# A change to a kernel

A Trainium2 kernel in raw Bass. Each change is traced through the code before it is run; then its result is given, and at the end why.

## The inputs

From the reference program:

~~~python
kernel_name = 'mk_vit_tower_postln_d1_tok_img1024_r4_bcb6dd'
~~~

The reference program's inputs, by name, type and shape:

~~~text
x: float32 [16, 3, 96, 96]
L0_tok_W: float32 [256, 768]
L0_tok_b: float32 [256]
L0_tok_cls_token: float32 [1, 1, 256]
L0_tok_pos_embedding: float32 [1, 37, 256]
L0_attn_ln1_g: float32 [256]
L0_attn_ln1_b: float32 [256]
L0_attn_ln2_g: float32 [256]
L0_attn_ln2_b: float32 [256]
L0_attn_q_U: float32 [256, 16, 48]
L0_attn_q_V: float32 [16, 48, 16]
L0_attn_q_b: float32 [16, 16]
L0_attn_k_U: float32 [256, 16, 48]
L0_attn_k_V: float32 [16, 48, 16]
L0_attn_k_b: float32 [16, 16]
L0_attn_v_U: float32 [256, 16, 48]
L0_attn_v_V: float32 [16, 48, 16]
L0_attn_v_b: float32 [16, 16]
L0_attn_out_U: float32 [256, 192]
L0_attn_out_V: float32 [192, 256]
L0_attn_out_b: float32 [256]
L0_attn_fc1_U: float32 [256, 128]
L0_attn_fc1_V: float32 [128, 1024]
L0_attn_fc1_b: float32 [1024]
L0_attn_fc2_U: float32 [1024, 128]
L0_attn_fc2_V: float32 [128, 256]
L0_attn_fc2_b: float32 [256]
L0_ffn_gate_w: float32 [15, 256]
L0_ffn_fc1_w: float32 [15, 512, 256]
L0_ffn_fc1_b: float32 [15, 512]
L0_ffn_geglu_mult: float32 [15, 256]
L0_ffn_fc2_w: float32 [15, 256, 256]
L0_ffn_fc2_b: float32 [15, 256]
L0_ffn_s_fc1_w: float32 [1024, 256]
L0_ffn_s_fc1_b: float32 [1024]
L0_ffn_s_geglu_mult: float32 [512]
L0_ffn_s_fc2_w: float32 [256, 512]
L0_ffn_s_fc2_b: float32 [256]
~~~

## The kernel

This version passes the check below. Parts that the changes do not touch are left out, as marked.

~~~python
from contextlib import ExitStack
import numpy as np
import concourse.bass as bass
from concourse import mybir
F32 = mybir.dt.float32
BF16 = mybir.dt.bfloat16
I32 = mybir.dt.int32
U32 = mybir.dt.uint32
ACT = mybir.ActivationFunctionType
ALU = mybir.AluOpType
AX = mybir.AxisListType
P = 128
B, CH, IMG, PATCH = 16, 3, 96, 16
NPATCH = (IMG // PATCH) ** 2
S = NPATCH + 1
T = B * S
NH = 2
HB = B // NH
HT = T // NH
HP = HB * NPATCH
D = 256
DC = D // P
KP = CH * PATCH * PATCH // P
EC = 256 + B * NPATCH
H, DH, R = 16, 16, 48
HC = P // DH
DV = DH + 1
RB = HC * R // P
COMPOSE = ((0, 0), (1, 0), (2, 1), (3, 2), (1, 1), (2, 2))
HR = HC // 2
# ... lines 31 to 33 left out
FIC = FI // P
E, TOPK, F, FS = 15, 3, 256, 512
NS = FS // F
NE = NS + E
FC = F // P
W1C, W2C = DC * 2 * F, FC * D
WC = W1C + W2C
# ... lines 41 to 46 left out
QROWS = QB + S
PSLOT = (1, 2, 4, 5, 0, 3)
TT = 5
LAST = T - (TT - 1) * P
# ... lines 51 to 57 left out
SUM_BANK = (6, 7, 5, 4, 3)
# ... lines 59 to 62 left out
TM = 64
# ... lines 64 to 75 stand in the diff
EARLY = 8
_v = 0
def _col(n):
    global _v
    _v += n
    return _v - n
C_TOKB, C_POS, C_CLS = _col(DC), _col(DC * S), _col(DC)
C_LN1G, C_LN1B, C_LN2G, C_LN2B = _col(DC), _col(DC), _col(DC), _col(DC)
C_QB, C_KB, C_VB = _col(DC), _col(DC), _col(DC)
C_FC1B, C_RES = _col(FIC), _col(2 * DC)
NVEC = _v
_v = 0
C_ID, C_BLK, C_GRP, C_CAUS, C_ROWS, C_HEAD = _col(P), _col(HR), _col(DC * G3), _col(S), _col(RB * 4), _col(H)
NCST = _v
_v = 0
C_TRI, C_IOTA, C_TILE, C_128E, C_CA = _col(P), _col(P), _col(NTT), _col(E), _col(E)
C_VALID, C_RESET, C_INV = _col(TT * E), _col(TT * E), _col(TOPK * TT)
# ... lines 93 to 98 stand in the diff
    ctx = ExitStack()
    with ctx:
        def sb(name, shape, dt=F32):
            return ctx.enter_context(nc.sbuf_tensor(name, shape, dt))
        def sem(name):
            return ctx.enter_context(nc.semaphore(name))
        emb_mem = sb("embed_sb", [P, KP * EC])
        emb = emb_mem[:, :].rearrange("p (k n) -> p k n", k=KP)
        tw_sb, pt_sb = emb[:, :, 0:D], emb[:, :, D:EC]
        pt_mem, tw_mem = emb_mem[:, 0:KP * B * NPATCH], emb_mem[:, KP * B * NPATCH:KP * EC]
        vec = sb("vec_sb", [P, NVEC])
        cst = sb("cst_sb", [P, NCST])
        ident = cst[:, C_ID:C_ID + P]
        ones_t = sb("ones_t", [P, P])
        ones_d = ones_t[:, :]
        spr = sb("spr", [P, NQ * P])
        eps_t = sb("eps_t", [P, 1])
        warm_t = sb("warm_t", [P, WARMS])
# ... lines 117 to 123 stand in the diff
        cT = cT_mem[:, :].rearrange("p (c t) -> p c t", c=DC)
        h1_mem = sb("h1", [P, DC * T])
        h1 = h1_mem[:, :].rearrange("p (c t) -> p c t", c=DC)
        hs = sb("hs", [P, DC, T])
        hs_mem = hs[:, :, :].rearrange("p c t -> p (c t)")
        wres = sb("wres", [P, E * WC])
# ... lines 130 to 144 left out
        fac_mem = sb("fac_mem", [P, ROWS_AHEAD * 2 * F])
# ... lines 146 to 148 left out
        ov_sb = fac_mem[0:RO, 5 * D:7 * D].rearrange("p (i d) -> p i d", i=2)
        wo = sb("wo", [P, DC, D])
# ... lines 151 to 158 stand in the diff
        sd = sb("ln_sd", [P, NH, QT])
        rs = sb("ln_rs", [P, NH, QT])
# ... lines 161 to 189 left out
        mult = sb("mult", [P, E * FC])
        rte = sb("rte", [P, NRTE])
        tri_bf = sb("tri_bf", [P, P], BF16)
        ones_bf = sb("ones_bf", [P, P], BF16)
        zrow = sb("zrow", [P, D])
# ... lines 195 to 201 left out
        picked = sb("picked", [P, 2, TOPK * TT])
# ... lines 203 to 206 left out
        start_t = sb("start_t", [P, TOPK * TT])
        place = sb("place", [P, 2, TOPK * TT])
# ... lines 209 to 215 stand in the diff
        moments = sb("moments", [P, TT, 2])
        dev = sb("dev", [P, 3, TT])
        hm = pt_mem[:, 0:FIC * HT].rearrange("p (f t) -> p f t", f=FIC)
        z1 = tw_mem[:, 0:T].rearrange("p (n t) -> p n t", n=NH)
# ... lines 220 to 229 stand in the diff
        gel = h0_mem[:, 0:2 * HT].rearrange("p (j t) -> p j t", j=2)
# ... lines 231 to 237 stand in the diff
        h3_mem = h3[:, :, :].rearrange("p c t -> p (c t)")
        copy_w1 = [stage_mem[:, 0:W1C], stage_mem[:, WC:WC + W1C], pt_mem[:, NXG * D:NXG * D + W1C],
# ... lines 240 to 246 stand in the diff
            return wres[:, bass.ds(e * WC + W1C + f * D, D)]
        def column(i):
# ... lines 249 to 254 stand in the diff
        ld_mlp = sem("ld_mlp")
        ld_sh = [sem(f"ld_sh{e}") for e in range(NS)]
# ... lines 257 to 263 stand in the diff
        init_done, tri_done = sem("init_done"), sem("tri_done")
        emb_mm, emb_done = sem("emb_mm"), sem("emb_done")
# ... lines 266 to 271 left out
        op_mm, op_done = sem("op_mm"), sem("op_done")
        sum_done = sem("sum_done")
        z1_mm, z1_done, hm_mm, hm_done = sem("z1_mm"), sem("z1_done"), sem("hm_mm"), sem("hm_done")
        z2_mm, z2_done, mo_mm, mo_done = sem("z2_mm"), sem("z2_done"), sem("mo_mm"), sem("mo_done")
        lg_mm, gt, top_done = sem("lg_mm"), sem("gate_chain"), sem("top_done")
        gt_exp = sem("gate_exp")
        g_mm, x_mm, gel_done, t1_done = sem("g_mm"), sem("x_mm"), sem("gel_done"), sem("t1_done")
        y_mm, y_done = sem("y_mm"), sem("y_done")
        scaled, scaled_a = sem("scaled"), sem("scaled_act")
# ... lines 281 to 287 stand in the diff
        own_done, tab_mm, tab_out, idx_done = sem("own_done"), sem("tab_mm"), sem("tab_out"), sem("idx_done")
        xt_mm, xt_done, f1_mm, ge_done, a_done = (sem(n) for n in ("xt_mm", "xt_done", "f1_mm", "ge_done", "a_done"))
        at_mm, at_done, y2_mm, ys_done = sem("at_mm"), sem("at_done"), sem("y2_mm"), sem("ys_done")
        fin_mm, fin_st, fin, fin_sd, fin_rs, fin_out = (
            sem(n) for n in ("fin_mm", "fin_st", "fin", "fin_sd", "fin_rs", "fin_out"))
# ... lines 293 to 299 left out
                self.aff = sem(name + "_aff") if "aff" in steps else None
# ... lines 301 to 307 stand in the diff
        def mm(o, w, x, start=True, stop=True):
            return nc.tensor.matmul(o, w, x, start=start, stop=stop)
# ... lines 310 to 330 left out
        def less_first(pool, e):
# ... lines 332 to 334 left out
            for c in range(DC):
                nc.gpsimd.tensor_tensor(w1(e, c), w1(e, c), row, ALU.subtract).then_inc(less_done, 1)
        def all_scaled(eng):
            eng.wait_ge(scaled, FC * (NS + MULT_POOL))
            eng.wait_ge(scaled_a, FC * (E - MULT_POOL))
        def rows_written(eng):
            for j in range(NYS):
# ... lines 342 to 356 stand in the diff
            sp.dma_start(fac_mem[:, 0:3 * DC * RB * DH], vrows).then_inc(ld_vr, 16)
# ... lines 358 to 397 left out
            def store_rows(lo, hi):
                full = min(hi, TT - 1)
                sp.dma_start(x_dram[lo * P:full * P, :].rearrange("(t p) d -> p t d", p=P),
                             rows_st[:, lo:full]).then_inc(st_x, 16)
            sp.wait_ge(xr_out, 1)
            store_rows(0, 2)
            sp.wait_ge(xr_out, 2)
            store_rows(2, 4)
            sp.wait_ge(xr_out, 3)
            sp.dma_start(x_dram[(TT - 1) * P:T, :], rows_st[0:LAST, TT - 1]).then_inc(st_x, 16)
            sp.wait_ge(less_done, DC * E)
            sp.dma_start(wres[0:1, :].rearrange("p (e n) -> p e n", e=E)[:, :, 0:2 * F],
                         bias1.rearrange("(o e) n -> o e n", o=1)).then_inc(ld_rte, 16)
            sp.wait_ge(comb_done, 2)
# ... lines 412 to 415 left out
            sp.dma_start(comb17[:, :], comb_dram[:, 0:T]).then_inc(ld_c17, 16)
            sp.wait_ge(own_done, 1)
            all_scaled(sp)
            for k in range(NCOPY):
                e = sp.value_load(owner_i[0:1, NT + k:NT + k + 1], min_val=0, max_val=E - 1)
                sp.wait_ge(f1_mm, 2 * k + 1)
# ... lines 422 to 433 stand in the diff
            sp.wait_ge(st_out, 16 * TT)
        @block.gpsimd
        def _(pool):
# ... lines 437 to 539 left out
            for i in range(NT - 4, NT):
# ... lines 541 to 549 stand in the diff
                nc.scalar.activation(sd[:, n], ps[:, ln.banks[n], VAR:VAR + QT], ACT.Sqrt,
                                     bias=eps_t[:, 0:1]).then_inc(ln.sd, 1)
            def warm(function):
                i = next(warms)
                nc.scalar.activation(warm_t[:, i:i + 1], eps_t[:, 0:1], function)
            warms = iter(range(WARMS))
            def affine_act(ln, n, gamma, beta, chunks=(0, 1)):
                for c in chunks:
                    act.wait_ge(ln.out, DC * n + c + 1)
                    nc.scalar.activation(xn[:, c, n * HT:(n + 1) * HT], sq[:, n, c], ACT.Identity,
                                         bias=vec[:, beta + c:beta + c + 1],
                                         scale=vec[:, gamma + c:gamma + c + 1]).then_inc(ln.aff, 1)
# ... lines 562 to 569 stand in the diff
                act.wait_ge(wt_mm, i + 1)
                nc.scalar.activation(wqkv[:, i].rearrange("p c d -> p (c d)"), ps[:, i, :], ACT.Copy) \
# ... lines 572 to 645 left out
            def mlp_gelu(g):
                f = g % FIC
                act.wait_ge(hm_mm, g + 1)
                nc.scalar.activation(hm[:, f], ps[:, HM_BANK + g % 2, 0:HT], ACT.Gelu_apprx_tanh,
                                     bias=vec[:, C_FC1B + f:C_FC1B + f + 1]).then_inc(hm_done, 1)
            for g in range(NH * FIC):
                mlp_gelu(g)
# ... lines 653 to 663 stand in the diff
# ... lines 664 to 670 left out
            def unit(k, u, e, n):
# ... lines 672 to 675 left out
                nc.scalar.activation(gel[:, j], ps[:, 4 + 2 * j, 0:HT], ACT.Gelu,
                                     bias=stage[:, e, WC + j:WC + j + 1]).then_inc(gel_done, 1)
                if k in (1, 2, 3):
                    rows_out(k - 1)
                if 3 <= k < 7:
                    for e in range(MULT_MLP + 2 * (k - 3), MULT_MLP + 2 * (k - 2)):
                        for f in range(FC):
                            expert_mult(e, f)
# ... lines 684 to 690 stand in the diff
                    act.wait_ge(f1_mm, i - 1)
                nc.scalar.activation(xT[:, i % 2].rearrange("p c s -> p (c s)"),
                                     ps[:, 6 + i % 2, 0:D], ACT.Copy).then_inc(xt_done, 1)
            def gate(i):
# ... lines 695 to 697 left out
                nc.scalar.activation(gel_r[:, i % 2], ps[:, 4 + i % 2, F:2 * F], ACT.Gelu).then_inc(ge_done, 1)
            def tile_out(i):
                act.wait_ge(y2_mm, i + 1)
# ... lines 701 to 734 stand in the diff
                    last_out(t - 1)
        @block.vector
        def _(dve):
            nc.vector.memset(fill[:, :], 0.0).then_inc(init_done, 1)
            nc.vector.memset(eps_t[:, :], EPS).then_inc(init_done, 1)
            nc.vector.memset(spr[:, :], 0.0).then_inc(spread_done, 1)
            nc.vector.memset(ones_d, 1.0 / D).then_inc(spread_done, 1)
# ... lines 742 to 747 stand in the diff
            nc.vector.memset(ones_bf[:, :], 1.0).then_inc(init_done, 1)
# ... lines 749 to 754 stand in the diff
            nc.vector.tensor_copy(caus_bf[:, :].rearrange("p (h s) -> p h s", h=HC),
# ... lines 756 to 788 stand in the diff
                dve.wait_ge(ld_mlp, 96)
                nc.vector.tensor_reduce(w_sum[:, 2:3], f2v[:, :], AX.X, ALU.add).then_inc(w_cen, 1)
                dve.wait_ge(w_cen, 1)
# ... lines 792 to 826 left out
            def scale(ln, n, src):
                dve.wait_ge(ln.bc, n + 1)
                for c in range(DC):
                    nc.vector.tensor_tensor(by_bank(sq[:, n, c]), by_bank(src[:, c]), spread_out(ln, n),
                                            ALU.mult).then_inc(ln.out, 1)
# ... lines 832 to 840 stand in the diff
            scale(ln1, 0, xc[:, 0])
            inverse_std(ln1, 1)
# ... lines 843 to 1062 left out
            def groups_hot():
                dve.wait_ge(rt, 21)
                nc.vector.tensor_tensor(hot_tile[:, :, :], place[:, 0].unsqueeze(2).to_broadcast([P, nq, NT]),
                                        rte[:, C_TILE_TM:C_TILE_TM + NT].unsqueeze(1).to_broadcast([P, nq, NT]),
                                        ALU.is_equal).then_inc(rt, 1)
# ... lines 1068 to 1074 stand in the diff
            def places_hot(k):
# ... lines 1076 to 1079 left out
            def owners():
                upto = over[:, 2]
# ... lines 1082 to 1108 stand in the diff
                    select()
# ... lines 1110 to 1134 left out
            def add_input(n):
                for c in range(DC):
                    dve.wait_ge(y_mm, 2 * FC * NS - 4 * (1 - n))
                    nc.vector.tensor_tensor(hs[:, c, n * HT:(n + 1) * HT], ps[:, 2 * n + c, 0:HT],
                                            h3[:, c, n * HT:(n + 1) * HT], ALU.add).then_inc(y_done, 1)
            add_input(0)
# ... lines 1141 to 1149 stand in the diff
                if i >= 2:
# ... lines 1151 to 1156 stand in the diff
                for i in range(max(j - 2, 0), j):
                    gated_in(i)
                if j == 0:
                    softmax_end()
# ... lines 1161 to 1179 stand in the diff
                    nc.vector.tensor_scalar(rows_st[0:rows, t], ps[0:rows, SUM_BANK[t], 0:D], moments[0:rows, t, 0:1],
                                            dev[0:rows, 1, t:t + 1], ALU.subtract, ALU.mult).then_inc(last_done, 1)
# ... lines 1182 to 1187 left out
        def _(pe):
# ... lines 1189 to 1202 stand in the diff
                    pe.wait_ge(ln.sq, DC * n + c + 1)
# ... lines 1204 to 1206 left out
                last.then_inc(ln.var, 1)
# ... lines 1208 to 1229 left out
                last.then_inc(wt_mm, 1)
# ... lines 1231 to 1237 stand in the diff
                                  pt_sb[:, k, n * HP:(n + 1) * HP], k == 0, k == KP - 1)
# ... lines 1239 to 1247 stand in the diff
            var(ln1, 1)
# ... lines 1249 to 1294 left out
            pe.wait_ge(ln1.aff, 2)
            for g in range(6):
# ... lines 1297 to 1303 stand in the diff
                for k in range(2):
# ... lines 1305 to 1307 left out
            pe.wait_ge(ln1.aff, 4)
# ... lines 1309 to 1456 left out
            def slot_table():
                for q in range(TOPK * TT):
# ... lines 1459 to 1466 stand in the diff
                j = u % 2
                pe.wait_ge(t1_done, k + 1)
                if k % 4 == 0:
                    pe.wait_ge(scaled, FC * NS)
                for c in range(DC):
                    last = mm(ps[:, 2 * n + c, 0:HT], stage[:, e, W1C + j * D + c * P:W1C + j * D + (c + 1) * P],
                              a_sh[:, u], k % 4 == 0, k % 4 == 3)
                last.then_inc(y_mm, 1)
            def unit(k, u, e, n):
# ... lines 1476 to 1504 left out
                if k == 6:
                    pe.wait_ge(idx_done, 1)
                    pe.wait_ge(tab_out, 2)
# ... lines 1508 to 1510 left out
                if k >= 2:
# ... lines 1512 to 1520 stand in the diff
                    last = nc.tensor.transpose(ps[:, 6 + i % 2, c * P:(c + 1) * P], xg[:, i % NXG, c * P:(c + 1) * P], ident)
                last.then_inc(xt_mm, 1)
            lower = {}
            def lower_expert(i):
                at = column(i)
                lower[i] = pe.value_load(owner_i[0:1, at:at + 1], min_val=0, max_val=E - 1)
# ... lines 1527 to 1547 left out
            def gated_transposed(i):
                pe.wait_ge(a_done, i + 1)
                if i == 0:
                    pe.wait_ge(y_done, NH * DC)
# ... lines 1552 to 1558 stand in the diff
# ... lines 1559 to 1566 left out
# ... lines 1567 to 1578 stand in the diff
# ... lines 1579 to 1584 left out
            for t in range(TT):
                rows = P if t < TT - 1 else LAST
                o = ps[0:rows, SUM_BANK[t], 0:D]
# ... lines 1588 to 1602 stand in the diff
    a = a.reshape((a.shape[0] // P, P) + a.shape[1:])
    return np.ascontiguousarray(np.moveaxis(a, 0, 1))
def kernel(**inputs):
# ... lines 1606 to 1614 left out
    cols = [_features(a["tok_b"]), _features(a["tok_pos_embedding"][0]), _features(a["tok_cls_token"][0, 0]),
            _features(a["attn_ln1_g"]), _features(a["attn_ln1_b"]), _features(a["attn_ln2_g"]),
            _features(a["attn_ln2_b"]), _features(a["attn_q_b"].reshape(H, DH)[heads].reshape(D)),
            _features(a["attn_k_b"].reshape(H, DH)[heads].reshape(D)),
            _features(a["attn_v_b"].reshape(D)), _features(a["attn_fc1_b"]),
            np.stack([_features(a["attn_out_b"]), _features(a["attn_fc2_b"])], axis=2)]
# ... lines 1621 to 1624 left out
    rows = ((P * block + p[:, :, None]) // R == 2 * block + np.arange(4)).reshape(P, RB * 4)
# ... lines 1626 to 1649 left out
    mult = np.concatenate([a["ffn_s_geglu_mult"].reshape(NS, F), a["ffn_geglu_mult"]])
# ... lines 1651 to 1658 left out
    arrays["mults"] = np.concatenate([columns(mult[e]) for e in range(NS, NE)], axis=1)
# ... lines 1660 to 1671 stand in the diff
# ... lines 1672 to 1675 left out
    y_dram = nc.dram_tensor("y_dram", (YROWS, D), F32, kind="Internal").ap()
# ... lines 1677 to 1679 left out
~~~

## The check

Each version is built for the chip and then run in the instruction-level simulator with its race detector on. The run must end, and the outputs must be finite and agree with the reference within bounds. A version can fail by a data race, a semaphore race, a deadlock, NaN or inf, wrong values, a read of memory that it has not written, or a refusal by the build. The simulator fills memory that was never written with NaN and refuses most reads of bytes that still belong to an earlier tile.

## Change 1, to the kernel above

~~~diff
--- before.py
+++ after.py
@@ -64,12 +64,20 @@
 PT = P // TM
 NT = ((T * TOPK - E) // TM + E + PT - 1) // PT
 NTT = NT * PT
-YROWS = NT * P + TOPK * T
+SUMS = 32
+PC = P // SUMS
+KS = TOPK * SUMS
+NSUM = (T + SUMS - 1) // SUMS
+SUM_LAST = T - (NSUM - 1) * SUMS
+YC = PC * (TT - 1)
+YROWS = NT * P + P * YC
+TILES_OUT = (0, 1, 2, 4, 3)
 NCOPY = NT - E
 NOVER = NTT - E
-RT_END = 27
+RT_END = 28
 NXG = 6
 NYS = 4
+NAR = 4
 ROWS_AHEAD = 4
 LESS_TO = (3, 6, 10, E)
 MULT_POOL, MULT_MLP = 5, 7
@@ -93,6 +101,7 @@
 C_PLACE, C_FIRST = _col(1), _col(TOPK * TT)
 C_DST, C_DUMP = _col(TOPK * TT), _col(NT)
 C_TILE_TM = _col(NT)
+C_COL = _col(TOPK * TT)
 NRTE = _v
 def vit_tower_kernel(nc, embed, vecs, csts, vrows, ut, out_u, out_v, fc1_u, fc1_v, fc2_u, fc2_v,
                      gate, shared, experts, mults, bias1, rtes, b2, out, comb_dram, x_dram, y_dram):
@@ -117,7 +126,6 @@
         ident_bf = sb("ident_bf", [P, S], BF16)
         caus_bf = sb("caus_bf", [P, HC * S], BF16)
         h0_mem = sb("h0", [P, DC * T])
-        h0 = h0_mem[:, :].rearrange("p (c t) -> p c t", c=DC)
         xn_mem = sb("xn", [P, DC * T])
         xn = xn_mem[:, :].rearrange("p (c t) -> p c t", c=DC)
         cT_mem = sb("cT", [P, DC * T])
@@ -151,8 +159,10 @@
         ln_mem = sb("ln_mem", [P, 2 * DC * T])
         xc, sq = (ln_mem[:, i * DC * T:(i + 1) * DC * T].rearrange("p (n c t) -> p n c t", n=NH, c=DC)
                   for i in range(2))
-        res_b = sb("res_b", [P, DC, 2])
         w_sum = sb("w_sum", [P, 3])
+        tw_sum = sb("tw_sum", [P, KP])
+        place_b = sb("place_b", [P, DC, S + 2])
+        res_b = place_b[:, :, S:S + 2]
         z_b = sb("z_b", [P, 1])
         nw = sb("nw", [P, 3, QT])
         nw_i = sb("nw_i", [P, QT], I32)
@@ -209,7 +219,7 @@
         upper = sb("upper", [P, TOPK * TT])
         owner_f = sb("owner_f", [P, NOVER])
         owner_i = sb("owner_i", [P, NOVER], I32)
-        tab = sb("tab", [P, 2, NT])
+        tab = sb("tab", [P, 3, NT])
         gather_i = sb("gather_i", [P, NT], U32)
         dest_i = sb("dest_i", [P, NT], U32)
         stats = sb("stats", [P, TT, 6])
@@ -220,10 +230,14 @@
         z2 = tw_mem[:, T:2 * T].rearrange("p (n t) -> p n t", n=NH)
         xg = pt_mem[:, 0:NXG * D].rearrange("p (i d) -> p i d", i=NXG)
         hot = pt_mem[:, NXG * D:NXG * D + TOPK * TT * P // 2].bitcast(BF16).rearrange("p (q s) -> p q s", q=TOPK * TT)
-        hot_mem = tw_mem[:, 0:TOPK * TT * 4 * NT // 2].bitcast(BF16)
-        hot_val = hot_mem[:, 0:TOPK * TT * 3 * NT].rearrange("p (q v i) -> p q v i", q=TOPK * TT, v=3)
-        hot_tile = hot_mem[:, TOPK * TT * 3 * NT:].rearrange("p (q i) -> p q i", q=TOPK * TT)
-        diag = emb_mem[:, NXG * D + WC:NXG * D + WC + TOPK * TT * P].rearrange("p (q s) -> p q s", q=TOPK * TT)
+        hot_mem = tw_mem[:, 0:(TOPK * TT * 5 * NT + 1) // 2].bitcast(BF16)
+        hot_val = hot_mem[:, 0:TOPK * TT * 4 * NT].rearrange("p (q v i) -> p q v i", q=TOPK * TT, v=4)
+        hot_tile = hot_mem[:, TOPK * TT * 4 * NT:TOPK * TT * 5 * NT].rearrange("p (q i) -> p q i", q=TOPK * TT)
+        mix_at = NXG * D + WC
+        mix_end = mix_at + PC * (TT - 1) * SUMS
+        mix = emb_mem[0:KS, mix_at:mix_end].rearrange("p (j t s) -> p j t s", j=PC, t=TT - 1)
+        mix_last = emb_mem[KS:P, mix_end:mix_end + PC * TOPK * SUMS].rearrange("p (j k s) -> p j k s", j=PC, k=TOPK)
+        y_sums = y_dram[NT * P:YROWS, :].rearrange("(p c) d -> p c d", p=P)
         owner_at = NXG * D + TOPK * TT * P // 2
         owner = pt_mem[:, owner_at:owner_at + NOVER * E].rearrange("p (i e) -> p i e", e=E)
         a_sh = xn_mem[:, 0:4 * HT].rearrange("p (u t) -> p u t", u=4)
@@ -231,7 +245,7 @@
         xT = cT_mem[:, 0:2 * D].rearrange("p (a c s) -> p a c s", a=2, c=DC)
         aT = cT_mem[:, 2 * D:4 * D].rearrange("p (a f s) -> p a f s", a=2, f=FC)
         gel_r = h1_mem[:, 0:2 * F].rearrange("p (a f) -> p a f", a=2)
-        a_r = h1_mem[:, 2 * F:4 * F].rearrange("p (a f) -> p a f", a=2)
+        a_r = fac_mem[:, 0:NAR * F].rearrange("p (a f) -> p a f", a=NAR)
         rows_st = ln_mem[:, 0:TT * D].rearrange("p (t d) -> p t d", t=TT)
         ys = ln_mem[:, TT * D:(TT + NYS) * D].rearrange("p (i d) -> p i d", i=NYS)
         f2u_mem = f2u[:, :, :].rearrange("p f r -> p (f r)")
@@ -240,7 +254,7 @@
                    f1v[:, 0:W1C], xn_mem[:, 0:W1C], h0_mem[:, 0:W1C]]
         copy_w2 = [stage_mem[:, W1C:WC], stage_mem[:, WC + W1C:2 * WC], pt_mem[:, NXG * D + W1C:NXG * D + WC],
                    f2u_mem[:, 0:W2C], f2u_mem[:, W2C:2 * W2C], h3_mem[:, 0:W2C]]
-        yr = wres[:, 0:TT * TOPK * D].rearrange("p (t k d) -> p t k d", t=TT, k=TOPK)
+        yr = wres[:, 0:YC * D].rearrange("p (c d) -> p c d", c=YC)
         def w1(e, c):
             return wres[:, bass.ds(e * WC + c * 2 * F, 2 * F)]
         def w2(e, f):
@@ -249,6 +263,7 @@
             return (i + NCOPY) % NT
         ps = ctx.enter_context(nc.psum_tensor("ps", [P, 8, 512], F32))
         ld_emb = [sem(f"ld_emb{k}") for k in range(KP)]
+        ld_pt = sem("ld_pt")
         ld_cst, ld_vec, ld_out = sem("ld_cst"), sem("ld_vec"), sem("ld_out_w")
         ld_qkv = [sem(f"ld_qkv{i}") for i in range(3)]
         ld_vr, vx_done, spread_done = sem("ld_vr"), sem("vx_done"), sem("spread_done")
@@ -257,7 +272,7 @@
         ld_w = [sem(f"ld_w{j}") for j in range(EARLY // 2)]
         ld_rte = sem("ld_rte")
         ld_xg = [sem(f"ld_xg{j}") for j in range(NXG)]
-        ld_y = [sem(f"ld_y{t}") for t in range(TT)]
+        ld_y = [sem(f"ld_y{t}") for t in range(TT - 1)]
         ld_c17, ld_copy = sem("ld_c17"), sem("ld_copy")
         st_comb, st_out, st_x = sem("st_comb"), sem("st_out"), sem("st_x")
         st_y = [sem(f"st_y{j}") for j in range(NYS)]
@@ -281,7 +296,7 @@
         ld_row = [sem(f"ld_row{j}") for j in range(ROWS_AHEAD)]
         less_done = sem("less_done")
         xr_mm, xr_out = sem("xr_mm"), sem("xr_out")
-        diag_done, last_done = sem("diag_done"), sem("last_done")
+        mix_done, last_done = sem("mix_done"), sem("last_done")
         mask_done, pos_mm, comb_done, rt, hot_done, pick_done = (
             sem(n) for n in ("mask_done", "pos_mm", "comb_done", "route", "hot_done", "pick_done"))
         rt_init = sem("route_init")
@@ -301,7 +316,7 @@
         ln1, ln2, ln3 = (
             Norm("ln1", 4, 6, steps=("out", "aff")), Norm("ln2", 0, 0, steps=("out",)), Norm("ln3", 0, 2, steps=("aff",)))
         f1u_done, nw_done = sem("f1u_done"), sem("nw_done")
-        mean_mm, centred_h0, w_cen = (sem(n) for n in ("mean_mm", "centred_h0", "w_cen"))
+        mean_mm, place_done, tw_cen, w_cen = (sem(n) for n in ("mean_mm", "place_done", "tw_cen", "w_cen"))
         VAR = 384
         def half(t, n):
             return t[:, :, n * HT:(n + 1) * HT]
@@ -342,15 +357,16 @@
                 eng.wait_ge(st_y[j], 16 * ((NT - 1 - j) // NYS + 1))
             eng.wait_ge(y2_mm, NT)
         def read_rows(eng, t):
-            rows = P if t < TT - 1 else LAST
-            at = NT * P + t * P * TOPK
-            eng.dma_start(yr[0:rows, t], y_dram[at:at + rows * TOPK, :].rearrange("(r k) d -> r k d", k=TOPK)) \
-                .then_inc(ld_y[t], 16)
+            cols = slice(PC * t, PC * (t + 1))
+            rows = P if PC * t < TOPK * (NSUM - YC) else KS
+            eng.dma_start(yr[0:rows, cols], y_sums[0:rows, cols]).then_inc(ld_y[t], 16)
         PROJ_BANK = (4, 5, 6, 7, 0, 1, 4, 5, 6, 7, 4, 5)
         block = ctx.enter_context(nc.Block())
         @block.sync
         def _(sp):
-            for k in range(KP):
+            sp.dma_start(tw_sb[:, 0], embed[:, 0, 0:D]).then_inc(ld_emb[0], 16)
+            sp.dma_start(pt_sb[:, 0], embed[:, 0, D:EC]).then_inc(ld_pt, 16)
+            for k in range(1, KP):
                 sp.dma_start(emb[:, k], embed[:, k]).then_inc(ld_emb[k], 16)
             sp.dma_start(vec[:, :], vecs).then_inc(ld_vec, 16)
             sp.dma_start(cst[:, :], csts).then_inc(ld_cst, 16)
@@ -422,12 +438,12 @@
                 sp.dma_start(copy_w1[k], wres[:, bass.ds(e * WC, W1C)]).then_inc(ld_copy, 16)
                 sp.dma_start(copy_w2[k], wres[:, bass.ds(e * WC + W1C, W2C)]).then_inc(ld_copy, 16)
             rows_written(sp)
-            for t in range(TT):
+            for t in range(TT - 1):
                 read_rows(nc.sync, t)
-            for t in range(TT):
+            for i, t in enumerate(TILES_OUT):
                 rows = P if t < TT - 1 else LAST
-                if t < TT - 1:
-                    sp.wait_ge(fin_out, t + 1)
+                if i < TT - 1:
+                    sp.wait_ge(fin_out, i + 1)
                 else:
                     sp.wait_ge(last_done, 1)
                 sp.dma_start(out[t * P:t * P + rows, :], rows_st[0:rows, t]).then_inc(st_out, 16)
@@ -541,9 +557,9 @@
                 scatter(i)
         @block.scalar
         def _(act):
-            def squares(ln, n, src, made, each):
-                for c in range(DC):
-                    act.wait_ge(made, DC * n + c + 1 if each else n + 1)
+            def squares(ln, n, src, made, ahead=0):
+                for c in range(DC):
+                    act.wait_ge(made, ahead + DC * n + c + 1)
                     nc.scalar.activation(sq[:, n, c], src[:, c], ACT.Square).then_inc(ln.sq, 1)
             def std(ln, n):
                 act.wait_ge(ln.var, n + 1)
@@ -562,8 +578,8 @@
             act.wait_ge(ld_vec, 16)
             act.wait_ge(init_done, 2)
             warm(ACT.Sqrt)
-            squares(ln1, 0, xc[:, 0], centred_h0, False)
-            squares(ln1, 1, xc[:, 1], centred_h0, False)
+            squares(ln1, 0, xc[:, 0], emb_done, NH)
+            squares(ln1, 1, xc[:, 1], emb_done, NH)
             std(ln1, 0)
             std(ln1, 1)
             def weights_out(i):
@@ -653,11 +669,11 @@
                 if 2 <= g < 2 + FC * (MULT_MLP - MULT_POOL):
                     expert_mult(MULT_POOL + (g - 2) // FC, g % FC)
                 if g == 1:
-                    squares(ln2, 1, half(h1, 1), op_done, True)
+                    squares(ln2, 1, half(h1, 1), op_done)
                 if g == 11:
-                    squares(ln3, 0, half(hs, 0), mo_done, True)
+                    squares(ln3, 0, half(hs, 0), mo_done)
             warm(ACT.Sqrt)
-            squares(ln3, 1, half(hs, 1), mo_done, True)
+            squares(ln3, 1, half(hs, 1), mo_done)
             std(ln3, 1)
             warm(ACT.Gelu)
             def rows_out(r):
@@ -684,7 +700,6 @@
             shared_units(unit)
             act.wait_ge(gt, 2)
             nc.scalar.activation(lg[:, :, 0:E], lg[:, :, 0:E], ACT.Exp).then_inc(gt_exp, 1)
-            warm(ACT.Gelu)
             def tile_in(i):
                 act.wait_ge(xt_mm, i + 1)
                 if i >= 2:
@@ -701,34 +716,34 @@
                 if i >= NYS:
                     act.wait_ge(st_y[i % NYS], 16 * (i // NYS))
                 nc.scalar.activation(ys[:, i % NYS], ps[:, i % 2, 0:D], ACT.Copy).then_inc(ys_done, 1)
-            def diagonal(q):
-                if q == 0:
-                    act.wait_ge(idx_done, 2)
-                    act.wait_ge(pick_done, 1)
-                nc.scalar.activation(diag[:, q], ident, ACT.Copy, scale=picked[:, 1, q:q + 1]).then_inc(diag_done, 1)
             tile_in(0)
             tile_in(1)
+            warm(ACT.Gelu)
             for j in range(0, NT, 2):
                 for i in range(j, min(j + 2, NT)):
                     gate(i)
+                    if j == 0:
+                        tile_in(i + 2)
                 for i in range(j + 2, min(j + 4, NT)):
-                    tile_in(i)
+                    if j:
+                        tile_in(i)
                 for i in range(max(j - 4, 0), max(j - 2, 0)):
                     tile_out(i)
-                for q in range(max(j - 4, 0), min(max(j - 2, 0), TOPK * TT)):
-                    diagonal(q)
             for i in range(NT - 3, NT):
                 tile_out(i)
             warm(ACT.Sqrt)
-            def last_sd(t):
+            def last_sd(i):
+                t = TILES_OUT[i]
                 rows = P if t < TT - 1 else LAST
-                act.wait_ge(fin, t + 1)
+                act.wait_ge(fin, i + 1)
                 nc.scalar.activation(dev[0:rows, 0, t:t + 1], moments[0:rows, t, 1:2], ACT.Sqrt,
                                      bias=eps_t[0:rows, 0:1]).then_inc(fin_sd, 1)
-            def last_out(t):
-                act.wait_ge(fin_rs, 2 * t + 2)
-                nc.scalar.activation(rows_st[:, t], ps[:, SUM_BANK[t], 0:D], ACT.Identity,
-                                     bias=dev[:, 2, t:t + 1], scale=dev[:, 1, t:t + 1]).then_inc(fin_out, 1)
+            def last_out(i):
+                t = TILES_OUT[i]
+                rows = P if t < TT - 1 else LAST
+                act.wait_ge(fin_rs, 2 * i + 2)
+                nc.scalar.activation(rows_st[0:rows, t], ps[0:rows, SUM_BANK[t], 0:D], ACT.Identity,
+                                     bias=dev[0:rows, 2, t:t + 1], scale=dev[0:rows, 1, t:t + 1]).then_inc(fin_out, 1)
             for t in range(TT):
                 last_sd(t)
                 if t:
@@ -742,6 +757,13 @@
             dve.wait_ge(spread_done, 1)
             for q in range(NQ):
                 nc.vector.memset(spr[SQ * q:SQ * q + 1, q * P:(q + 1) * P], 1.0).then_inc(spread_done, 1)
+            def centre_chunk(k):
+                dve.wait_ge(ld_emb[k], 16)
+                nc.vector.tensor_reduce(tw_sum[:, k:k + 1], tw_sb[:, k], AX.X, ALU.add).then_inc(tw_cen, 1)
+                dve.wait_ge(tw_cen, 2 * k + 1)
+                nc.vector.scalar_tensor_tensor(tw_sb[:, k], tw_sum[:, k:k + 1].to_broadcast([P, D]), -1.0 / D,
+                                               tw_sb[:, k], ALU.mult, ALU.add).then_inc(tw_cen, 1)
+            centre_chunk(0)
             nc.vector.memset(comb[:, :, :], 1.0).then_inc(init_done, 1)
             nc.vector.memset(lg[:, :, :], -BIG).then_inc(init_done, 1)
             nc.vector.memset(mask[:, :, :], 0.0).then_inc(init_done, 1)
@@ -749,6 +771,26 @@
             nc.vector.memset(zrow[:, :], 0.0).then_inc(init_done, 1)
             nc.vector.memset(low_bits[:, :], TM - 1).then_inc(rt_init, 1)
             nc.vector.memset(tm_t[:, :], float(TM)).then_inc(rt_init, 1)
+            for k in range(1, KP):
+                centre_chunk(k)
+            def place_biases():
+                dve.wait_ge(ld_vec, 16)
+                pos = vec[:, C_POS:C_POS + DC * S].rearrange("p (c s) -> p c s", c=DC)
+                nc.vector.tensor_tensor(place_b[:, :, 1:S], pos[:, :, 1:S],
+                                        vec[:, C_TOKB:C_TOKB + DC].unsqueeze(2).to_broadcast([P, DC, NPATCH]),
+                                        ALU.add).then_inc(place_done, 1)
+                nc.vector.tensor_tensor(place_b[:, :, 0], pos[:, :, 0], vec[:, C_CLS:C_CLS + DC],
+                                        ALU.add).then_inc(place_done, 1)
+                nc.vector.tensor_copy(place_b[:, :, S:S + 2], vec[:, C_RES:C_RES + 2 * DC].rearrange("p (c v) -> p c v", c=DC)) \
+                    .then_inc(place_done, 1)
+            def centre_biases():
+                dve.wait_ge(mean_mm, 1)
+                nc.vector.tensor_tensor(place_b[:, :, :], place_b[:, :, :],
+                                        ps[:, 6, 0:S + 2].unsqueeze(1).to_broadcast([P, DC, S + 2]),
+                                        ALU.subtract).then_inc(place_done, 1)
+            def by_image(x):
+                return x.rearrange("p (b s) -> p b s", b=HB)
+            place_biases()
             dve.wait_ge(ld_cst, 16)
             for at in (0, QB):
                 nc.vector.tensor_copy(ident_bf[at:at + QB, :], cst[at:at + QB, C_ID + at:C_ID + at + S]).then_inc(init_done, 1)
@@ -756,33 +798,19 @@
                                   cst[:, C_CAUS:C_CAUS + S].unsqueeze(1).to_broadcast([P, HC, S])).then_inc(init_done, 1)
             for u in range(2):
                 nc.vector.tensor_copy(v3[:, u, :, DH], cst[0:G3 * S, C_HEAD:C_HEAD + H]).then_inc(init_done, 1)
-            dve.wait_ge(ld_vec, 16)
-            pos = vec[:, C_POS:C_POS + DC * S].rearrange("p (c s) -> p c s", c=DC)
-            for c in range(DC):
-                hv = h0[:, c, :].rearrange("p (b s) -> p b s", b=B)
-                nc.vector.tensor_scalar(hv[:, :, 0], pos[:, c, 0:1].to_broadcast([P, B]),
-                                        vec[:, C_CLS + c:C_CLS + c + 1], None, ALU.add).then_inc(emb_done, 1)
+            centre_biases()
+            dve.wait_ge(place_done, 4)
             for n in range(NH):
+                nc.vector.tensor_copy(xc[:, n].rearrange("p c (b s) -> p c b s", b=HB)[:, :, :, 0],
+                                      place_b[:, :, 0:1].to_broadcast([P, DC, HB])).then_inc(emb_done, 1)
+            for n in range(NH):
                 for c in range(DC):
                     dve.wait_ge(emb_mm, 2 * n + c + 1)
-                    hv = h0[:, c, :].rearrange("p (b s) -> p b s", b=B)
-                    nc.vector.scalar_tensor_tensor(
-                        hv[:, n * HB:(n + 1) * HB, 1:S],
+                    nc.vector.tensor_tensor(
+                        by_image(xc[:, n, c])[:, :, 1:S],
                         ps[:, 2 * n + c, 0:HP].rearrange("p (b s) -> p b s", b=HB),
-                        vec[:, C_TOKB + c:C_TOKB + c + 1],
-                        pos[:, c, 1:S].unsqueeze(1).to_broadcast([P, HB, NPATCH]),
-                        ALU.add, ALU.add).then_inc(emb_done, 1)
-            def centre(n):
-                dve.wait_ge(mean_mm, n + 1)
-                nc.vector.tensor_tensor(
-                    xc[:, n], half(h0, n),
-                    ps[:, 6 + n, 0:HT].unsqueeze(1).to_broadcast([P, DC, HT]),
-                    ALU.subtract).then_inc(centred_h0, 1)
-            def centre_biases():
-                dve.wait_ge(mean_mm, NH + 1)
-                nc.vector.tensor_tensor(
-                    res_b[:, :, :], vec[:, C_RES:C_RES + 2 * DC].rearrange("p (c v) -> p c v", c=DC),
-                    ps[:, 3, 0:2].unsqueeze(1).to_broadcast([P, DC, 2]), ALU.subtract).then_inc(centred_h0, 1)
+                        place_b[:, c, 1:S].unsqueeze(1).to_broadcast([P, HB, NPATCH]),
+                        ALU.add).then_inc(emb_done, 1)
             def centre_weights():
                 dve.wait_ge(ld_out, 32)
                 nc.vector.tensor_reduce(w_sum[0:RO, 0:2], ov_sb[:, :, :], AX.X, ALU.add).then_inc(w_cen, 1)
@@ -832,9 +860,6 @@
             def composed_out(i):
                 dve.wait_ge(cmp_mm, i + 1)
                 nc.vector.tensor_copy(wT[:, i].rearrange("p c d -> p (c d)"), ps[:, i, :]).then_inc(wt_out, 1)
-            centre(0)
-            centre(1)
-            centre_biases()
             composed_out(0)
             inverse_std(ln1, 0)
             composed_out(1)
@@ -1068,7 +1093,7 @@
                 dve.wait_ge(rt, 22)
                 nc.vector.tensor_scalar(hot_val[:, :, 0], hot_tile[:, :, :], rte[:, C_PLACE:C_PLACE + 1], None,
                                         ALU.mult).then_inc(rt, 1)
-                for v, of in ((1, C_FIRST), (2, C_DST)):
+                for v, of in ((1, C_FIRST), (2, C_DST), (3, C_COL)):
                     nc.vector.tensor_tensor(hot_val[:, :, v], hot_tile[:, :, :],
                                             rte[:, of:of + nq].unsqueeze(2).to_broadcast([P, nq, NT]),
                                             ALU.mult).then_inc(rt, 1)
@@ -1082,27 +1107,23 @@
                 nc.vector.tensor_tensor(owner[:, :, :], upto.unsqueeze(1).to_broadcast([P, NOVER, E]),
                                         rte[:, C_TILE:C_TILE + NOVER].unsqueeze(2).to_broadcast([P, NOVER, E]),
                                         ALU.is_le).then_inc(rt, 1)
-                dve.wait_ge(rt, 26)
+                dve.wait_ge(rt, 27)
                 nc.vector.tensor_reduce(owner_f[:, :], owner[:, :, :], AX.X, ALU.add).then_inc(rt, 1)
                 dve.wait_ge(rt, RT_END)
                 nc.vector.tensor_scalar(owner_i[:, :], owner_f[:, :], E - 1.0, None,
                                         ALU.min).then_inc(own_done, 1)
             def tables():
                 dve.wait_ge(tab_mm, 1)
-                tabs = ps[:, 3, 0:3 * NT]
-                nc.vector.tensor_copy(tab[:, :, :].rearrange("p v i -> p (v i)"), tabs[:, NT:3 * NT]).then_inc(tab_out, 1)
+                tabs = ps[:, 3, 0:4 * NT]
+                nc.vector.tensor_copy(tab[:, :, :].rearrange("p v i -> p (v i)"), tabs[:, NT:4 * NT]).then_inc(tab_out, 1)
                 dve.wait_ge(tab_out, 1)
                 nc.vector.tensor_tensor(gather_i[:, :], tabs[:, 0:NT], tab[:, 0], ALU.add).then_inc(idx_done, 1)
-                nc.vector.tensor_tensor(tab[:, 0], tabs[:, 0:NT], tab[:, 0], ALU.add).then_inc(tab_out, 1)
+                nc.vector.scalar_tensor_tensor(tab[:, 1], tabs[:, 0:NT], float(YC), tab[:, 1],
+                                               ALU.mult, ALU.add).then_inc(tab_out, 1)
                 dve.wait_ge(tab_out, 2)
-                nc.vector.scalar_tensor_tensor(tab[:, 0], tab[:, 0], float(TOPK), tab[:, 1],
-                                               ALU.mult, ALU.add).then_inc(tab_out, 1)
+                nc.vector.tensor_tensor(tab[:, 1], tab[:, 1], tab[:, 2], ALU.add).then_inc(tab_out, 1)
                 dve.wait_ge(tab_out, 3)
-                nc.vector.tensor_scalar(tab[:, 1], tab[:, 0], 0.5, float((NT - 1) * P), ALU.is_gt, ALU.mult).then_inc(tab_out, 1)
-                dve.wait_ge(tab_out, 4)
-                nc.vector.tensor_tensor(tab[:, 0], tab[:, 0], tab[:, 1], ALU.add).then_inc(tab_out, 1)
-                dve.wait_ge(tab_out, 5)
-                nc.vector.tensor_tensor(dest_i[:, :], tab[:, 0], rte[:, C_DUMP:C_DUMP + NT],
+                nc.vector.tensor_tensor(dest_i[:, :], tab[:, 1], rte[:, C_DUMP:C_DUMP + NT],
                                         ALU.max).then_inc(idx_done, 1)
             def routing(k):
                 if k == 1:
@@ -1141,9 +1162,11 @@
             add_input(1)
             def gated(i):
                 dve.wait_ge(ge_done, i + 1)
-                if i >= 2:
-                    dve.wait_ge(at_mm, i - 1)
-                nc.vector.tensor_tensor(a_r[:, i % 2], ps[:, 4 + i % 2, 0:F], gel_r[:, i % 2],
+                if i == 0:
+                    dve.wait_ge(less_done, DC * E)
+                if i >= NAR:
+                    dve.wait_ge(at_mm, i - NAR + 1)
+                nc.vector.tensor_tensor(a_r[:, i % NAR], ps[:, 4 + i % 2, 0:F], gel_r[:, i % 2],
                                         ALU.mult).then_inc(a_done, 1)
             def gated_in(i):
                 dve.wait_ge(at_mm, i + 1)
@@ -1151,6 +1174,20 @@
                     dve.wait_ge(y2_mm, i - 1)
                 nc.vector.tensor_copy(aT[:, i % 2].rearrange("p f s -> p (f s)"),
                                       ps[:, 2 + i % 2, 0:F]).then_inc(at_done, 1)
+            def mixing(j, k):
+                rows = slice(SUMS * j, SUMS * (j + 1))
+                nc.vector.tensor_tensor(
+                    mix[SUMS * k:SUMS * (k + 1), j],
+                    cst[rows, C_ID + SUMS * j:C_ID + SUMS * (j + 1)].unsqueeze(1).to_broadcast([SUMS, TT - 1, SUMS]),
+                    picked[rows, 1, k * TT:(k + 1) * TT - 1].unsqueeze(2).to_broadcast([SUMS, TT - 1, SUMS]),
+                    ALU.mult).then_inc(mix_done, 1)
+            def mixing_last(j):
+                rows = slice(SUMS * j, SUMS * (j + 1))
+                nc.vector.tensor_tensor(
+                    mix_last[:, j],
+                    cst[rows, C_ID + SUMS * j:C_ID + SUMS * (j + 1)].unsqueeze(1).to_broadcast([SUMS, TOPK, SUMS]),
+                    picked[rows, 1].rearrange("p (k t) -> p k t", t=TT)[:, :, TT - 1:TT].to_broadcast([SUMS, TOPK, SUMS]),
+                    ALU.mult).then_inc(mix_done, 1)
             for j in range(0, NT, 2):
                 for i in range(j, min(j + 2, NT)):
                     gated(i)
@@ -1161,19 +1198,29 @@
                     weigh()
                 if j == 2:
                     choose_weights()
+                if j == 4:
+                    dve.wait_ge(pick_done, 1)
+                if 4 <= j < 4 + 2 * PC:
+                    for k in range(TOPK):
+                        mixing((j - 4) // 2, k)
+                if j == 4 + 2 * PC:
+                    for k in range(NSUM - YC):
+                        mixing_last(k)
             gated_in(NT - 1)
-            def last_norm(t):
+            def last_norm(i):
+                t = TILES_OUT[i]
                 rows = P if t < TT - 1 else LAST
-                dve.wait_ge(fin_mm, t + 1)
+                dve.wait_ge(fin_mm, i + 1)
                 nc.vector.bn_stats(stats[0:rows, t], ps[0:rows, SUM_BANK[t], 0:D]).then_inc(fin_st, 1)
-                dve.wait_ge(fin_st, t + 1)
+                dve.wait_ge(fin_st, i + 1)
                 nc.vector.bn_aggr(moments[0:rows, t], stats[0:rows, t]).then_inc(fin, 1)
-            def last_scale(t):
+            def last_scale(i):
+                t = TILES_OUT[i]
                 rows = P if t < TT - 1 else LAST
-                dve.wait_ge(fin_sd, t + 1)
+                dve.wait_ge(fin_sd, i + 1)
                 nc.vector.reciprocal(dev[0:rows, 1, t:t + 1], dev[0:rows, 0, t:t + 1]).then_inc(fin_rs, 1)
-                dve.wait_ge(fin_rs, 2 * t + 1)
-                if t < TT - 1:
+                dve.wait_ge(fin_rs, 2 * i + 1)
+                if i < TT - 1:
                     nc.vector.tensor_scalar(dev[0:rows, 2, t:t + 1], moments[0:rows, t, 0:1], dev[0:rows, 1, t:t + 1], -1.0,
                                             ALU.mult, ALU.mult).then_inc(fin_rs, 1)
                 else:
@@ -1189,14 +1236,11 @@
             def keep_clock(bank, count):
                 for _ in range(count):
                     mm(ps[:, bank, 0:HT], fill[:, 0:P], fill[:, :])
-            def mean(n):
-                for c in range(DC):
-                    pe.wait_ge(emb_done, 2 * n + 3 + c)
-                    last = mm(ps[:, 6 + n, 0:HT], ones_d, h0[:, c, n * HT:(n + 1) * HT], c == 0, c == DC - 1)
-                last.then_inc(mean_mm, 1)
             def bias_means():
-                for c in range(DC):
-                    last = mm(ps[:, 3, 0:2], ones_d, vec[:, C_RES + 2 * c:C_RES + 2 * c + 2], c == 0, c == DC - 1)
+                pe.wait_ge(spread_done, 2)
+                pe.wait_ge(place_done, 3)
+                for c in range(DC):
+                    last = mm(ps[:, 6, 0:S + 2], ones_d, place_b[:, c], c == 0, c == DC - 1)
                 last.then_inc(mean_mm, 1)
             def var(ln, n):
                 for c in range(DC):
@@ -1231,7 +1275,11 @@
             pe.wait_ge(init_done, 1)
             keep_clock(7, 12)
             for k in range(KP):
-                pe.wait_ge(ld_emb[k], 16)
+                if k == 0:
+                    pe.wait_ge(ld_pt, 16)
+                if k == KP - 2:
+                    bias_means()
+                pe.wait_ge(tw_cen, 2 * k + 2)
                 for n in range(NH):
                     for c in range(DC):
                         last = mm(ps[:, 2 * n + c, 0:HP], tw_sb[:, k, c * P:(c + 1) * P],
@@ -1239,9 +1287,6 @@
                         if k == KP - 1:
                             last.then_inc(emb_mm, 1)
             pe.wait_ge(ld_cst, 16)
-            mean(0)
-            mean(1)
-            bias_means()
             compose(0)
             var(ln1, 0)
             compose(1)
@@ -1297,7 +1342,8 @@
                 if g == 2:
                     weight_transposed(2)
                 projection(g)
-            pe.wait_ge(centred_h0, NH + 1)
+            pe.wait_ge(place_done, 4)
+            pe.wait_ge(emb_done, NH + 2 * DC)
             pe.wait_ge(ld_out, 32)
             pe.wait_ge(w_cen, 3)
             for c in range(DC):
@@ -1459,8 +1505,8 @@
                     if q % TT == 0:
                         pe.wait_ge(hot_done, q // TT + 1)
                     if q == 0:
-                        pe.wait_ge(rt, 25)
-                    last = mm(ps[:, 3, 0:3 * NT], hot[:, q],
+                        pe.wait_ge(rt, 26)
+                    last = mm(ps[:, 3, 0:4 * NT], hot[:, q],
                               hot_val[:, q].rearrange("p v i -> p (v i)"), q == 0, q == TOPK * TT - 1)
                 last.then_inc(tab_mm, 1)
             def down(k, u, e, n):
@@ -1512,9 +1558,10 @@
                     down(k - 2, (u + 2) % 4, (k - 2) // FC % NS, (k - 2) // (NS * FC))
             shared_units(unit)
             down(6, 2, 1, 1)
-            down(7, 3, 1, 1)
             def tile_transposed(i):
                 pe.wait_ge(ld_xg[i % NXG], 16 * (i // NXG + 1))
+                if i < 2:
+                    pe.wait_ge((gel_done, t1_done)[i], 2 * NS * FC)
                 if i >= 2:
                     pe.wait_ge(xt_done, i - 1)
                 for c in range(DC):
@@ -1552,7 +1599,7 @@
                 if i >= 2:
                     pe.wait_ge(at_done, i - 1)
                 for f in range(FC):
-                    last = nc.tensor.transpose(ps[:, 2 + i % 2, f * P:(f + 1) * P], a_r[:, i % 2, f * P:(f + 1) * P], ident)
+                    last = nc.tensor.transpose(ps[:, 2 + i % 2, f * P:(f + 1) * P], a_r[:, i % NAR, f * P:(f + 1) * P], ident)
                 last.then_inc(at_mm, 1)
             def second(i):
                 pe.wait_ge(at_done, i + 1)
@@ -1567,12 +1614,17 @@
             for i in range(2):
                 lower_expert(i)
                 tile_transposed(i)
+            down(7, 3, 1, 1)
             for j in range(0, NT, 2):
                 for i in range(j, min(j + 2, NT)):
                     first(i)
+                    if j == 0:
+                        tile_transposed(i + 2)
+                        lower_expert(i + 2)
                 for i in range(j + 2, min(j + 4, NT)):
-                    tile_transposed(i)
-                    lower_expert(i)
+                    if j:
+                        tile_transposed(i)
+                        lower_expert(i)
                 for i in range(max(j - 2, 0), j):
                     gated_transposed(i)
                 for i in range(max(j - 4, 0), max(j - 2, 0)):
@@ -1588,15 +1640,28 @@
                 mm(o, comb17[:, t * P:t * P + rows], b2_sb[:, :], True, False)
                 for c in range(DC):
                     mm(o[:, c * P:(c + 1) * P], hs[:, c, t * P:t * P + rows], ident, False, False)
-            keep_clock(2, 8)
-            pe.wait_ge(diag_done, TOPK * TT)
-            for t in range(TT):
-                rows = P if t < TT - 1 else LAST
+                keep_clock(2, 2)
+            def whole_sums(t):
                 pe.wait_ge(ld_y[t], 16)
+                for j in range(PC):
+                    last = mm(ps[SUMS * j:SUMS * (j + 1), SUM_BANK[t], 0:D], mix[:, j, t], yr[0:KS, PC * t + j],
+                              False, True)
+                last.then_inc(fin_mm, 1)
+            def last_sums(t):
                 for k in range(TOPK):
-                    last = mm(ps[0:rows, SUM_BANK[t], 0:D], diag[0:rows, k * TT + t, 0:rows], yr[0:rows, t, k],
-                              False, k == TOPK - 1)
+                    for j in range(NSUM - YC):
+                        rows = SUMS if j < NSUM - YC - 1 else SUM_LAST
+                        last = mm(ps[SUMS * j:SUMS * j + rows, SUM_BANK[t], 0:D], mix_last[0:rows, j, k, 0:rows],
+                                  yr[KS:KS + rows, TOPK * j + k], False, k == TOPK - 1)
                 last.then_inc(fin_mm, 1)
+            pe.wait_ge(mix_done, TOPK * PC + NSUM - YC)
+            for i, t in enumerate(TILES_OUT):
+                if i in (1, 2, 4):
+                    keep_clock(2, 3)
+                if t < TT - 1:
+                    whole_sums(t)
+                else:
+                    last_sums(t)
 def _features(a):
     a = np.asarray(a)
     a = np.moveaxis(a, -1, 0)
@@ -1660,12 +1725,14 @@
     arrays["bias1"] = b1[NS:]
     e_, q_ = np.arange(E), np.arange(TOPK * TT)
     token = (q_ % TT)[None, :] * P + p
+    c_ = token // SUMS
     arrays["rtes"] = np.concatenate([
         p < np.arange(P)[None, :], np.tile(np.arange(P), (P, 1)), np.tile(np.arange(NTT), (P, 1)),
         np.tile(TM * (NOVER + e_), (P, 1)), np.tile(-TM * (NOVER + 1 + e_), (P, 1)),
         np.repeat(np.arange(TT)[None, :] * P + p < T, E, axis=1), np.tile(np.tile(e_ > 0, TT), (P, 1)),
-        np.where(token < T, 0, 2 * NTT * TM), p, np.tile(P * (q_ % TT), (P, 1)),
-        np.tile(P + q_ // TT, (P, 1)), P * np.arange(NT)[None, :] + p, np.tile(TM * np.arange(NT), (P, 1))], axis=1).astype(f32)
+        np.where(token < T, 0, 2 * NTT * TM), p % SUMS, P * (q_ % TT)[None, :] + p // SUMS * SUMS,
+        np.where(c_ < YC, NT * P + SUMS * YC * (q_ // TT)[None, :], NT * P + KS * YC), P * np.arange(NT)[None, :] + p, np.tile(TM * np.arange(NT), (P, 1)),
+        np.where(c_ < YC, c_, TOPK * (c_ - YC) + q_ // TT)], axis=1).astype(f32)
     arrays["b2"] = np.concatenate([a["ffn_s_fc2_b"][None], np.zeros((NS - 1, D), f32), a["ffn_fc2_b"]])
     arrays = {k: np.ascontiguousarray(v) for k, v in arrays.items()}
     nc = bacc.Bacc("TRN2", target_bir_lowering=False, num_devices=1)
~~~

### Trace

1. The hunks in order.
- Constants: SUMS=32, PC=4, KS=96, NSUM=19, SUM_LAST=16, YC=16, YROWS, TILES_OUT, RT_END=28, NAR=4; rte gains `C_COL`.
- Memory: `h0` view dropped; `place_b` and `tw_sum` added; `tab` grows to 3; `hot_val` has v=4; `diag` becomes `mix`/`mix_last`; `a_r` moves to `fac_mem`; `yr` is [P,16,D].
- Semaphores: `ld_pt`, `mix_done`, `place_done`, `tw_cen`; `ld_y` has 4.
- Sync: first embed load split, `y_sums` reads, output order.
- Scalar: squares wait `emb_done`; diagonals removed; `tile_in(2)` earlier.
- Vector: token weights centred, bias means, direct write of `xc`, tables, `a_r` slots, mixing.
- Tensor: means removed, `bias_means` in bank 6, early transposes in banks 6 and 7, new final sums.
- Host: place, first, destination and column tables.

2. Geometry. T=592, TT=5, LAST=80. NT=(27+15+1)//2=21. Destination rows start at 2688; y_sums covers 128*16=2048 rows, which is the growth in YROWS. Do the host columns follow `_col` order? PLACE, FIRST, DST, DUMP, TILE_TM, COL: yes, and `p` is [P,1], so the new where-results are [P,15].

3. Destination value. `tab[:,1] = tabs0*16 + dst`, then `+ tab[:,2]`. For token c<16: 2688+512k+16s+c, which is y_sums partition 32k+s, column c. For c≥16: 4224+16s+3(c-16)+k, partition 96+s, column 3j+k. The bf16 entries are below 32, multiples of 32 up to 608, 2688=21·128, 3200=25·128, 3712=29·128, 4224=33·128, and small columns: all exact. Empty slots give 0 and the max picks a dump row below 2688. Gather is s+first=token.

4. Route counts. After `hot_tile`, value 0 brings rt to 23 and the three others to 24, 25, 26; PE waits 26. `owner` makes 27, which is waited, and the reduce 28=RT_END. `tab_out` goes 1, 2, 3 with waits 1, 2, 3. PE reuses bank 3 after idx_done 1 and tab_out 2, the two later PSUM reads. `hot_mem` is 788 words holding 1576 bf16; 1575 are used. Closed.

5. Token weights. `centre_chunk(0)`: reduce gives tw_cen 1, waited as 2k+1; subtract gives 2; PE waits 2. k=5: 11, then 12; PE waits 12. The mean over D is subtracted from each contraction row, which zeroes the output's feature mean. Patches: k=0 by `ld_pt`; k≥1 through ld_emb[k] and the Vector wait.

6. Biases. place_done 1..3, then PE at k=4 waits 3 and spread_done 2 (spr, ones_d). Vector reaches place_done 3 after chunk 5 and waits for nothing of PE there, so no cycle. Bank 6 columns 0:39 are read in `centre_biases`, giving 4. The bank's later ln1 use follows `xc`, the squares and the variance, hence that read.

7. `xc`. Class columns give emb_done 1, 2; the four halves 3..6. Scalar waits 2+2n+c+1: 3, 4, 5, 6, each after the class columns. `scale` follows ln.bc, which descends from those squares.

8. Removed waits. `mean(0)` and `mean(1)` waited emb_done 3..6, so `compose(0)` came after Vector's reads of banks 0..3. Now `compose(0)` follows only `pe.wait_ge(ld_cst, 16)`. `composed_out(0)` reads `ps[:, 0, :]`, so compose writes bank 0, while Vector reads `ps[:, 0, 0:HP]` after emb_mm 1. Can they overlap? The body of `compose` with its own waits is left out. If it has no emb_done wait, this is a race; the printed lines cannot decide that. It stays open as the largest risk. The added wait for emb_done 6 before the output projection covers Vector's read of bank 3; it comes too late for bank 0 under `compose(0)`.

9. Early transposes. Units alternate parity, and the last (j=1) uses banks 6 and 7. `tile_transposed(0)` writes 6 after gel_done 8; `tile_transposed(1)` writes 7 after t1_done 8. There are 2·2·2=8 units, so both counts are reachable. `down(7)` comes before `first(0)`, and the copy into `stage_mem` waits f1_mm 1, so its weights survive.
In the loop: first(0), transpose 2 (xt_done 1), first(1), transpose 3 (xt_done 2). Scalar: gate(0), tile_in(2) with f1_mm 1, gate(1), tile_in(3) with f1_mm 2. No cycle.

10. `a_r` in `fac_mem` columns 0:1024. The pool's row reads end with less_done 30, waited at i=0. Does this add a deadlock? SP loads `wres[0:1]` bias rows only after less_done 30 as well, and no printed pool step before it needs a_done. Slot reuse: i=4 waits at_mm 1, i=20 waits at_mm 17, the transpose of tile 16. Closed.

11. Mixing. `mix` is emb_mem 3072:3584 on partitions 0..95; `mix_last` is 3584:3968 on 96..127. `hot_mem` is 3456:4244, whose reads ended at tab_mm, already waited by Vector. `copy_w2[2]` ends at 3072. j=4,6,8,10 give 12 increments, j=12 gives 3; PE waits 15. Both inputs start at 32j, the same quadrant, so the Trainium skill's two-input hang condition in "VectorE: DVE Perf Modes" is not met. Output starts are 32k or 96, at 32 partitions.

12. Final sums. `whole_sums`: K=96, M=32 into partitions 32j; column 4t+j holds tokens 128t+32j+s, matching the weights. `last_sums`: operands both start at 96, outputs at 0, 32, 64 with rows 32, 32, 16. The skill's TensorE page allows these starts. The base matmuls set the bits and `start` is False afterwards, so all accumulate. Within bank 3 the new matmuls share one row tile. The PSUM page's warning concerns different row tiles of one tiling mode in one bank and quadrant; the 128-row hs writes there are of another mode, and the `comb17` write there, with 80 output partitions, likely is too.

13. Unwritten DRAM? `read_rows(1)` and `(2)` take 128 rows. Partitions 112..127 of columns 6..8, and 96..127 of columns 9..11, are never scattered. The copy moves filler NaN into `yr`, but the matmuls read `yr[0:96]` (all tokens below 512) and `yr[96:96+rows]`, with 16 rows for columns 6..8. No arithmetic consumes the filler. Whether the plain copy itself is refused is a smaller open risk.

14. Reads for `last_sums` need columns 0..8, loaded by t=0,1,2, all waited before i=3. Final counts: fin_rs is 2 for each i<4; i=4 waits 9. Scalar waits 2i+2. SP stores tile 3 after last_done. `keep_clock(2, …)` follows the at_done wait that `gated_transposed` and `second` place on bank 2's readers. Growth of SBUF is under 600 bytes.

15. Weighing. No printed line gives a certain fault. The riskiest new access is `mix`/`yr` with permuted rows, closed by the index sums in steps 3 and 12. The ranked doubts are bank 0 under `compose(0)`, then the copy of unscattered rows. Forecast: it passes.

Verdict before the run: it passes the check (chance of passing: 62 in 100).

### Result

The version produced NaN or inf.

~~~text
NonfiniteError: y_dram has 8192 nan elements, 6.25%
~~~

## Trying a fix

Step 13 already found this fault. The message's 8192 NaN elements are 32 rows of 256, 6.25% of the 512 rows `read_rows(1)` copies: partitions 112..127 of columns 6 and 7. The copy itself is refused; `read_rows(2)` has the same slip. Only written rows may be read, in this version the scattered ones.

~~~diff
--- before.py
+++ after.py
@@ -359,6 +359,5 @@
         def read_rows(eng, t):
             cols = slice(PC * t, PC * (t + 1))
-            rows = P if PC * t < TOPK * (NSUM - YC) else KS
-            eng.dma_start(yr[0:rows, cols], y_sums[0:rows, cols]).then_inc(ld_y[t], 16)
+            eng.dma_start(yr[0:KS, cols], y_sums[0:KS, cols]).then_inc(ld_y[t], 16)
         PROJ_BANK = (4, 5, 6, 7, 0, 1, 4, 5, 6, 7, 4, 5)
         block = ctx.enter_context(nc.Block())
@@ -441,4 +440,7 @@
             for t in range(TT - 1):
                 read_rows(nc.sync, t)
+            full = TOPK * (NSUM - YC - 1)
+            for rows, lo, hi in ((SUMS, 0, full), (SUM_LAST, full, full + TOPK)):
+                sp.dma_start(yr[KS:KS + rows, lo:hi], y_sums[KS:KS + rows, lo:hi]).then_inc(ld_y[2], 16)
             for i, t in enumerate(TILES_OUT):
                 rows = P if t < TT - 1 else LAST
@@ -1643,5 +1645,5 @@
                 keep_clock(2, 2)
             def whole_sums(t):
-                pe.wait_ge(ld_y[t], 16)
+                pe.wait_ge(ld_y[t], 48 if t == 2 else 16)
                 for j in range(PC):
                     last = mm(ps[SUMS * j:SUMS * (j + 1), SUM_BANK[t], 0:D], mix[:, j, t], yr[0:KS, PC * t + j],
~~~

Partitions 0..95 of all 16 columns are scattered, as are 96..127 of columns 0..5 and 96..111 of columns 6..8, so no copy meets filler. `ld_y[2]` receives three increments of 16, and PE waits for all 48 before `last_sums`. No semaphore or memory is added. The remaining risk is a later fault that the refusal hid, in the final sums. Chance of passing: 83 in 100.

The patched version passed the check.

The pass confirms that the refused source bytes were the unscattered rows. It does not test each new copy alone, and nothing was run on a chip. The patch cures the unwritten read by narrowing the copies, though the sums use the same values as before. The change stays whole. `whole_sums(2)` now also waits for tail rows that it does not use. To spare that, the two tail copies could have a semaphore of their own, on which `last_sums` waits. A wait for 16 on the shared `ld_y[2]` would race, because the increments of the tail copies are ordered neither after that wait nor after the increments of `read_rows(2)`.

## Why change 1 failed

A DMA source counts as a read: the check refuses NaN filler in the rows that it copies even if nobody uses the values. That rule comes from the message. Before the change, `read_rows` took `P` rows per tile, or `LAST`, times `TOPK`: exactly the 1776 rows that the scatters fill, with no padding between them. A chip would copy stale DRAM and ignore it (not run).

The trace in hindsight. Step 13 found the bytes, then closed them with "No arithmetic consumes the filler" and left the copy as "a smaller open risk". It assumed that only a computing reader matters. The stated check lists NaN or inf and a read of memory that the version has not written among its failures, and the copy `eng.dma_start(yr[0:rows, cols], y_sums[0:rows, cols])` is itself a read. The gap holds on every schedule, so it should have ranked first.

Step 15 then wrote "No printed line gives a certain fault", although step 13 had named the unscattered rows, and ranked `compose(0)` on bank 0 above them. The patched version leaves that order as it was and passed the race detector, so the doubt of step 8 was not the failure; that pass does not settle the chip.

Step 2 also misstated the buffer: 2048 is the row count of `y_sums`, while `YROWS` grew only from `NT * P + 1776` to `NT * P + 2048`, by 272 rows. The scatters still carry 1776 token rows, so 272 rows of `y_sums` are never written. The index sums of steps 3 and 12 stand.

To carry over. When a change gives a DRAM scratch buffer a padded layout, compare the rectangle of each bulk read with the set of rows actually scattered. Under this check an unwritten row that a DMA copies is a failure even if no later instruction uses it.
